# A change to a kernel

A Trainium2 kernel in raw Bass. Each change is traced through the code before it is run; then its result is given, and at the end why.

## The inputs

The reference program's inputs, by name, type and shape:

~~~text
x: float32 [32, 256, 128]
adj: float32 [32, 256, 256]
L0_gnn_w_se: float32 [3, 128]
L0_gnn_b_se: float32 [3]
L0_gnn_conv1_w: float32 [128, 128, 1]
L0_gnn_bn1_g: float32 [128]
L0_gnn_bn1_b: float32 [128]
L0_gnn_bn1_m: float32 [128]
L0_gnn_bn1_v: float32 [128]
L0_gnn_conv2_w: float32 [128, 128, 17]
L0_gnn_bn2_g: float32 [128]
L0_gnn_bn2_b: float32 [128]
L0_gnn_bn2_m: float32 [128]
L0_gnn_bn2_v: float32 [128]
L0_gnn_w_msg: float32 [128, 128]
L0_gnn_b_msg: float32 [128]
L0_gnn_w_ih: float32 [384, 256]
L0_gnn_b_ih: float32 [384]
L0_gnn_w_hh: float32 [384, 128]
L0_gnn_b_hh: float32 [384]
~~~

## The kernel

This version passes the check below. Parts that the changes do not touch are left out, as marked.

~~~python
from contextlib import ExitStack
import numpy as np
import concourse.bass as bass
from concourse import mybir
ALU = mybir.AluOpType
ACT = mybir.ActivationFunctionType
F32 = mybir.dt.float32
F32R = mybir.dt.float32r
P = 128
B = 32
N = 256
TAPS = 17
PAD = 8
EPS = 1e-5
GB = 8
NG = B // GB
C = GB * N
PH = 4
NI = N // PH
J = (N + 2 * PAD) // PH
JP = PAD // PH
CH = 512
NC = C // CH
MB = N // P
NB = CH // P
TG = TAPS // 4
SL = GB * J
QS = SL // NC
KIND = 16
Q = GB // 4
MW = P + 4
D2, D3, H3, F0, F1, F2, F3, E1, E3 = range(9)
NS = 9
S01, S02, S13, S23, S0123 = range(4, 9)
NSUM = 5
PRODUCTS = [
    (H3, S0123, True), (D2, S02, True), (D3, S13, False),
    (E1, S01, True), (F0, 0, True), (F1, 1, False),
    (E3, S23, False), (F2, 2, False), (F3, 3, False),
]
NP = len(PRODUCTS)
G1, G2, B1, B2, M1, M2, V1, V2, BIR, BIZ, BHR, BHZ, BHN, BIN = range(14)
KNM = 14
NPAR = 15
ISD1, ISD2, SC1, SC2, SH1, SH2, TM1, TM2, BR, BZ, BH, NSC2 = range(12)
NVEC = 12
W1, HHR, HHZ, HHN, ICR, ICZ, ICN, IMR, IMZ, IMN = range(10)
NW = 10
NF = 2
WARM = 14
SQH, SQL = 12, 13
def build(nc, xt_d, xn_d, adj_d, first_d, wsm_d, wcv_d, idn_d, bmsg_d, out_d):
    with ExitStack() as ctx:
        def sb(name, shape, dt=F32):
            return ctx.enter_context(nc.sbuf_tensor(name, shape, dt))
        def sem(name):
            return ctx.enter_context(nc.semaphore(name))
        x = sb("x", [P, C])
        xr = sb("xr", [P, 4, CH])
        xs, r = xr[:, 0:2, :], xr[:, 2:4, :]
        x_hi, x_lo = sb("x_hi", [P, C], F32R), sb("x_lo", [P, C], F32R)
        xn = sb("xn", [P, C // P, P])
        adj = sb("adj", [P, 2, 2, MB, N])
        H = sb("H", [P, PH, SL])
        EF = sb("EF", [P, 2, 10, QS])
# ... lines 66 to 69 left out
        w_hi, w_lo = w_hl[:, 0], w_hl[:, 1]
        first = sb("first", [P, P + MW + NPAR])
        w_first, wm, cst = first[:, 0:P], first[:, P:P + MW], first[:, P + MW:]
# ... lines 73 to 76 left out
        S = sb("S", [P, Q, MB, 4, 4])
        sq3, sq, sqn = sb("sq3", [P, MB * 4, 3]), sb("sq", [P, MB * 4, 1]), sb("sqn", [P, MB * 4, 1])
        U = sb("U", [P, 2, MB, 4, 32], F32R)
        LR = sb("LR", [P, 2, N], F32R)
# ... lines 81 to 84 left out
        A = [z[:, 0], r[:, 0], z[:, 1], r[:, 1]]
# ... lines 86 to 104 left out
        bank = [ctx.enter_context(nc.psum_tensor(f"bank{i}", [P, CH], F32)) for i in range(8)]
        conv1_bank = bank[0]
# ... lines 107 to 114 left out
        conv1_first_bank = [bank[0], bank[2], bank[3], bank[4]]
        lr_first_bank = [bank[5], bank[0]]
        msg_first_bank = [bank[1], bank[0], bank[2], bank[3]]
        x_loaded = [sem(f"x_loaded{k}") for k in range(NC)]
        xs_loaded = [sem(f"xs_loaded{s}") for s in range(2)]
# ... lines 120 to 123 left out
        first_loaded, gatesw_loaded = sem("first_loaded"), sem("gatesw_loaded")
        warm_ready = sem("warm_ready")
        pconst_ready, eps_added, pool_step = sem("pconst_ready"), sem("eps_added"), sem("pool_step")
        vec_ready, setup_step = sem("vec_ready"), sem("setup_step")
        whi_ready, small_ready, gatesw_ready = sem("whi_ready"), sem("small_ready"), sem("gatesw_ready")
        tapsum_ready, cwhi_ready, cw_ready = sem("tapsum_ready"), sem("cwhi_ready"), sem("cw_ready")
        xhi_ready, x_ready = sem("xhi_ready"), sem("x_ready")
        conv1_done, h_ready = sem("conv1_done"), sem("h_ready")
# ... lines 132 to 137 left out
        h3hi_ready, h3_ready = sem("h3hi_ready"), sem("h3_ready")
# ... lines 139 to 153 left out
        block = ctx.enter_context(nc.Block())
        def chunk(t, k):
            return t[:, k * CH:(k + 1) * CH]
        def nodes(t, b, mb):
            return t[:, b * N + mb * P:b * N + (mb + 1) * P]
        def both_blocks(bank):
            return bank[:, 0:MB * MW].rearrange("p (m c) -> p m c", m=MB)
        def part(t, s, k):
            return t[:, s, k * QS:(k + 1) * QS]
        def phase(t, c):
            return t[:, :].rearrange("p (b c i) -> p c b i", b=GB, c=PH)[:, c]
        def inner(c):
            return H[:, c, :].rearrange("p (b j) -> p b j", b=GB)[:, :, JP:JP + NI]
        def grid(t):
            return t.rearrange("p (b i) -> p b i", b=GB)
        def odd_e(k):
            return EF[:, k % 2, 0:4, :].rearrange("p (a two) j -> p a two j", two=2)[:, :, 1, :]
        def f32(ap):
            return ap.bitcast(F32)
        @block.sync
        def _(sp):
            def load_x(g, k):
                sp.dma_start(chunk(x, k), xt_d[g, :, k * CH:(k + 1) * CH]).then_inc(x_loaded[k], 16)
            def load_xs(g, k):
                sp.dma_start(xs[:, k % 2], xt_d[g, :, k * CH:(k + 1) * CH]).then_inc(xs_loaded[k % 2], 16)
            def load_xn(g, k):
                sp.dma_start(xn[:, NB * k:NB * k + NB, :],
                             xn_d[g, :, NB * k:NB * k + NB, :]).then_inc(xn_loaded[k], 16)
            def load_adj(g, pair):
                sp.dma_start(adj[:, pair % 2], adj_d[g, pair]).then_inc(adj_loaded[pair % 2], 16)
            def store(g, k):
                sp.wait_ge(out_ready, 4 * g + k + 1)
                sp.dma_start(out_d[g, :, NB * k:NB * k + NB, :],
                             xn[:, NB * k:NB * k + NB, :]).then_inc(out_stored[k], 16)
            def store_last(g):
                def rows(a, b):
                    return out_d[g, :, a:b, :], xn[:, a:b, :]
                sp.wait_ge(out_ready, 4 * g + 1)
                sp.dma_start(*rows(0, NB)).then_inc(out_stored[0], 16)
                for k in (1, 2):
                    sp.wait_ge(act_out_ready, k)
                    sp.dma_start(*rows(NB * k, NB * k + NB)).then_inc(out_stored[k], 16)
                k = NC - 1
                sp.wait_ge(out_ready, 4 * g + 2)
                sp.dma_start(*rows(NB * k, NB * k + 2)).then_inc(out_stored[k], 16)
                sp.wait_ge(act_out_ready, 3)
                sp.dma_start(*rows(NB * k + 2, NB * k + NB)).then_inc(out_stored[k], 16)
            def load_adj_late(g, pair):
                sp.wait_ge(a_ready, 8 * g + 2 * pair - 2)
                load_adj(g, pair)
            sp.dma_start(first[:, :], first_d[:, :]).then_inc(first_loaded, 16)
            sp.dma_start(bmsg, bmsg_d[:, :]).then_inc(bias_loaded, 16)
            sp.dma_start(taps[:, :, :], wcv_d[:, 0:TAPS - 1, :]).then_inc(taps_loaded, 16)
# ... lines 207 to 249 left out
            with sp.Fori(0, NG - 2) as g:
                group(g, True)
            group(NG - 2, False)
            store_last(NG - 1)
            for k in range(NC):
                sp.wait_ge(out_stored[k], 16 * NG + (16 if k == NC - 1 else 0))
        @block.tensor
        def _(pe):
            def mm(out, lhs, rhs, start=False, stop=False):
                return nc.tensor.matmul(out, lhs, rhs, start=start, stop=stop, skip_group_check=True)
            def three(out, w_h, w_l, v_h, v_l, start, stop):
                mm(out, w_h, v_h, start=start)
                mm(out, w_h, v_l)
                return mm(out, w_l, v_h, stop=stop)
            def conv1(g, k, first=False):
                pe.wait_ge(x_ready, 4 * g + k + 1)
                if k >= 1 and not first:
                    pe.wait_ge(h_ready, 4 * g + k)
                out = conv1_first_bank[k] if first else conv1_bank
                three(out[:, :], w_hi[:, W1, :], w_lo[:, W1, :], chunk(x_hi, k), chunk(x_lo, k),
                      True, True).then_inc(conv1_done, 1)
            def messages(g, b, first=False):
                if first and b >= 4:
                    pe.wait_ge(msg_ready, b - 3)
                elif first and b >= 1:
                    pe.wait_ge(h_ready, b)
                elif b >= 2:
                    pe.wait_ge(msg_ready, 8 * g + b - 1)
                out, k = both_blocks(msg_first_bank[b % 4] if first else msg_bank[b % 2]), b // 2
                src = xr[:, k] if first else xs[:, k % 2]
                rows = bmsg_r[:, :].rearrange("p (o d) -> p o d", o=1).broadcast_to([P, MB, MW])
                mm(out, ones_r[:, :], rows, start=True)
                for mb in range(MB):
                    at = (b % 2) * N + mb * P
                    last = mm(out[:, mb], src[:, at:at + P], wm[:, :], stop=(mb == MB - 1))
                last.then_inc(msg_done, 1)
            def turn_rows(g, q, first=False):
                pe.wait_ge(rows_ready, 2 * g + q + 1)
                out = (lr_first_bank if first else lr_bank)[q]
                for i in range(2):
                    for mb in range(MB):
                        last = nc.tensor.transpose(out[:, i * N + mb * P:i * N + (mb + 1) * P],
                                                   f32(U[:, i, mb]).rearrange("p b k -> p (b k)"), idn[:, :])
                last.then_inc(lr_done, 1)
            def distances(g, q, first=False):
                pe.wait_ge(lr_ready, 2 * g + q + 1)
                if q == 1:
# ... lines 297 to 306 left out
            def gather(g, b, first):
                pair = b // 2
                pe.wait_ge(a_ready, 8 * g + b + 1)
                if b == 0:
                    pe.wait_ge(lr_ready, 2 * g + (1 if first else 2))
                elif b == 2:
                    if first:
# ... lines 314 to 375 left out
            def mix_stage(g, first):
                for n in range(NP):
                    conv2(g, n, first)
                    if first:
                        first_between(n)
                    elif n == 0:
                        turn(g - 1, NC - 1, False)
                        pe.wait_ge(z_ready, 4 * g)
                        pe.wait_ge(hn_ready, 4 * g)
                        pe.wait_ge(narg_ready, 4 * g)
                        distances(g, 0)
                        pe.wait_ge(msg_ready, 8 * g + 7)
                        turn_rows(g, 1)
                    if n == 3 and not first:
                        distances(g, 1)
                    if n >= 1 and not first:
                        gather(g, n - 1, first)
            def gates(g, k, last):
                xk, mk, ck = ((chunk(a, k), chunk(b, k)) for a, b in ((x_hi, x_lo), (m_hi, m_lo), (c_hi, c_lo)))
                def part(out, w, v, start=False, stop=False):
                    return three(out[:, :], w_hi[:, w, :], w_lo[:, w, :], v[0], v[1], start, stop)
                if k >= 1:
# ... lines 398 to 428 left out
            def turn(g, k, last):
                pe.wait_ge(f_ready, 4 * g + k + 1)
                if k == 2 and not last:
                    pe.wait_ge(lr_ready, 2 * g + 3)
                elif k in (1, 2):
                    pe.wait_ge(y_ready, 4 * g + k)
                elif k == NC - 1 and not last:
                    pe.wait_ge(h_ready, 4 * g + 8)
                for j in range(NB):
                    turned = nc.tensor.transpose(turn_bank[k][:, j * P:(j + 1) * P],
                                                 r[:, k % 2, j * P:(j + 1) * P], idn[:, :])
                turned.then_inc(turn_done, 1)
            def gates_final(g):
                k = NC - 1
                xk, mk, ck = ((chunk(a, k), chunk(b, k)) for a, b in ((x_hi, x_lo), (m_hi, m_lo), (c_hi, c_lo)))
                def part(out, w, v, start=False, stop=False):
                    return three(out[:, :], w_hi[:, w, :], w_lo[:, w, :], v[0], v[1], start, stop)
                pe.wait_ge(r_ready, 4 * g + k)
# ... lines 447 to 459 left out
            def turn_final(g):
                k = NC - 1
                for h in range(2):
                    pe.wait_ge(f_ready, 4 * g + k + 1 + h)
                    for j in range(2 * h, 2 * h + 2):
                        turned = nc.tensor.transpose(turn_final_bank[h][:, j * P:(j + 1) * P],
                                                     r[:, k % 2, j * P:(j + 1) * P], idn[:, :])
                    turned.then_inc(turn_done, 1)
            def gru_stage(g, last):
                for k in range(NC):
                    if last and k == NC - 1:
                        gates_final(g)
                        turn_final(g)
                    else:
                        gates(g, k, last)
                        if k >= 1:
                            turn(g, k - 1, last)
                    if not last:
                        messages(g + 1, 2 * k)
                        messages(g + 1, 2 * k + 1)
            def warm(n):
                for _ in range(n):
                    mm(bank[7][:, :], ones_r[:, :], ones_r[:, :].rearrange("p (o d) -> p o d", o=1).broadcast_to([P, 4, P]),
                       start=True, stop=True)
            pe.wait_ge(warm_ready, 2)
            warm(WARM)
            pe.wait_ge(small_ready, 1)
            for k in range(NC):
                conv1(0, k, True)
            pe.wait_ge(small_ready, 2)
            for b in range(4):
                messages(0, b, True)
            mix_stage(0, True)
            pe.wait_ge(gatesw_ready, 1)
            with pe.Fori(0, NG - 1) as g:
                gru_stage(g, False)
                mix_stage(g + 1, False)
            gru_stage(NG - 1, True)
        @block.scalar
        def _(act):
            def v(c):
                return vec[:, c:c + 1]
            def split_x(g, k, first):
                if first:
                    act.wait_ge(xs_loaded[min(k, 1)], 16)
                    src = xr[:, k]
                else:
                    act.wait_ge(xs_loaded[k % 2], 32 * g + 16 * (k // 2))
                    src = xs[:, k % 2]
                    act.wait_ge(gx_done, 4 * g + k - 3)
                nc.scalar.activation(chunk(x_hi, k), src, ACT.Copy).then_inc(xhi_ready, 1)
            def relu1(g, k, first=False):
                act.wait_ge(conv1_done, 4 * g + k + 1)
                src = (conv1_first_bank[k] if first else conv1_bank)[:, :].rearrange("p (b c i) -> p b c i", b=2, c=PH)
                dst = H[:, :, :].rearrange("p c (b j) -> p b c j", b=GB)[:, 2 * k:2 * k + 2, :, JP:JP + NI]
                nc.scalar.activation(dst, src, ACT.Relu, bias=v(SH1), scale=v(SC1)).then_inc(h_ready, 1)
            def message(g, b, first=False):
                act.wait_ge(msg_done, 8 * g + b + 1)
                out = both_blocks(msg_first_bank[b % 4] if first else msg_bank[b % 2])
                nc.scalar.activation(msg[:, b], out[:, :, 0:P], ACT.Relu)
                nc.scalar.activation(S[:, b // 4, :, b % 4, :], out[:, :, P:MW], ACT.Copy).then_inc(msg_ready, 1)
            def operands(g, q, first=False):
                act.wait_ge(lr_done, 2 * g + q + 1)
                if q == 1:
                    act.wait_ge(dist_done, 8 * g + 4)
                src = (lr_first_bank if first else lr_bank)[q]
                nc.scalar.activation(LR[:, :, :], src[:, :].rearrange("p (i n) -> p i n", i=2),
                                     ACT.Copy).then_inc(lr_ready, 1)
            def weights(g, b):
                act.wait_ge(dist_done, 8 * g + b + 1)
                if b >= 4:
                    act.wait_ge(nmp_done, 8 * g + b - 3)
                nc.scalar.activation(A[b % 4], dist_bank[b % 4][:, :], ACT.Exp).then_inc(exp_ready, 1)
            def sums_hi(g, pair):
                act.wait_ge(nmp_done, 8 * g + 2 * pair + 2)
                nc.scalar.activation(chunk(m_hi, pair), nmp_bank[pair % 2][:, :], ACT.Copy).then_inc(mhi_ready, 1)
            def h3_hi(g, k):
                act.wait_ge(h_ready, 4 * g + k + 1)
                nc.scalar.activation(part(V_hi, H3, k), part(H, 3, k), ACT.Copy).then_inc(h3hi_ready, 1)
            def d_hi(g, k):
                act.wait_ge(d_ready, 4 * g + k + 1)
                nc.scalar.activation(V_hi[:, D2:D3 + 1, k * QS:(k + 1) * QS], EF[:, k % 2, 8:10, :],
                                     ACT.Copy).then_inc(vahi_ready, 1)
            def slot_high(slot, src, done, n):
                act.wait_ge(done, n)
                nc.scalar.activation(V_hi[:, slot, :], src, ACT.Copy).then_inc(slot_hi, 1)
            def late_hi(g, k):
                act.wait_ge(ef_ready, 4 * g + k - 3)
                nc.scalar.activation(V_hi[:, F0:F3 + 1, k * QS:(k + 1) * QS], EF[:, k % 2, 4:8, :], ACT.Copy)
                nc.scalar.activation(V_hi[:, E1:E3 + 1, k * QS:(k + 1) * QS], odd_e(k), ACT.Copy).then_inc(vbhi_ready, 1)
            def shared(g, j, first):
                act.wait_ge(conv2_done, NP * g + 3 * j + 1)
                if j == 2:
                    act.wait_ge(prod_used, 6 * g + 2)
                if first and j == 0:
                    act.wait_ge(cw_ready, 2)
                src, dst = conv2_bank[(3 * j) % 2][:, :], (S_first if first else S_later)[j]
                nc.scalar.activation(dst, src, ACT.Identity,
                                     bias=(v(SH2) if j == 0 else 0.0), scale=v(SC2)).then_inc(s_ready, 1)
            def relu2(g, c):
                act.wait_ge(t_ready, 4 * g + c + 1)
                nc.scalar.activation(phase(c_hi, c), inner(c), ACT.Relu).then_inc(chi_ready, 1)
            def mix_stage(g, first):
                if first:
                    slot_high(E1, E_all[:, 1], elow_ready, 1)
                    shared(g, 0, first)
                    slot_high(F0, F_one, slot_diff, 1)
                    operands(0, 0, True)
                    tap_hi(0)
                    tap_hi(1)
                    act.wait_ge(hhr_ready, 1)
                    weights(g, 0)
                    weights(g, 1)
                    slot_high(F1, F_one, slot_diff, 2)
                    weights(g, 2)
                    weights(g, 3)
                    sum_hi(3)
                    slot_high(E3, E_all[:, 3], ehigh_ready, 1)
                    shared(g, 1, first)
                    operands(g, 1, True)
                    tap_hi(2)
                    slot_high(F2, F_one, slot_diff, 3)
                    tap_hi(3)
                    weights(g, 4)
                    sums_hi(g, 0)
                    weights(g, 5)
                    slot_high(F3, F_one, slot_diff, 4)
                    sums_hi(g, 1)
                else:
                    late_hi(g, 2)
                    weights(g, 0)
                    weights(g, 1)
                    late_hi(g, 3)
                    shared(g, 0, first)
                    operands(g, 1)
                    weights(g, 2)
                    weights(g, 3)
                    sums_hi(g, 0)
                    shared(g, 1, first)
                    weights(g, 4)
                    sums_hi(g, 1)
                    weights(g, 5)
                relu2(g, 0)
                weights(g, 6)
                shared(g, 2, first)
                relu2(g, 1)
                weights(g, 7)
                if first:
                    gates_hi()
                sums_hi(g, 2)
                relu2(g, 2)
                sums_hi(g, 3)
                relu2(g, 3)
            def normalise(g, k, js=range(NB)):
                act.wait_ge(shift_ready, k)
                for j in js:
                    n = NB * k + j
                    last = nc.scalar.activation(xn[:, n, :], xn[:, n, :], ACT.Identity, bias=shift[:, k, j:j + 1],
                                                scale=rstd[:, n:n + 1])
                last.then_inc(act_out_ready, 1)
            def gru_stage(g, last):
                for k in range(NC):
                    final = last and k == NC - 1
                    if not last:
                        split_x(g + 1, k, False)
                        if k == NC - 1:
                            operands(g + 1, 0)
                    act.wait_ge(rhn_done, 4 * g + k + 1)
                    nc.scalar.activation(r[:, k % 2, :], r_bank[:, :], ACT.Tanh, bias=v(BR), scale=0.5).then_inc(r_ready, 1)
                    nc.scalar.activation(hn[:, k % 2, :], hn_bank[:, :], ACT.Identity, bias=v(BH),
                                         scale=0.5).then_inc(hn_ready, 1)
                    if not last and k in (1, 2):
                        late_hi(g + 1, k - 1)
                    if not last:
                        relu1(g + 1, k)
                        h3_hi(g + 1, k)
                    if not final:
                        act.wait_ge(z_done, 4 * g + k + 1)
                        nc.scalar.activation(z[:, k % 2, :], z_bank[:, :], ACT.Tanh, bias=v(BZ),
                                             scale=0.5).then_inc(z_ready, 1)
                    act.wait_ge(narg_ready, 4 * g + k + 1)
                    nc.scalar.activation(hn[:, k % 2, :], hn[:, k % 2, :], ACT.Tanh,
                                         bias=cst[:, BIN:BIN + 1]).then_inc(n_ready, 1)
                    if not last:
                        message(g + 1, 2 * k)
                        d_hi(g + 1, k)
                        message(g + 1, 2 * k + 1)
                    if final:
                        act.wait_ge(z_done, 4 * g + k + 1)
                        for h in range(2):
                            half = slice(h * N, (h + 1) * N)
                            nc.scalar.activation(z[:, k % 2, half], z_bank[:, half], ACT.Tanh, bias=v(BZ),
                                                 scale=0.5).then_inc(z_ready, 1)
                        normalise(g, 1)
                        normalise(g, 2)
                        normalise(g, 3, (2, 3))
            act.dma_start(xr[:, 0], xt_d[0, :, 0:CH]).then_inc(xs_loaded[0], 16)
            rest = xr[:, 1:4, :].rearrange("p k n -> p (k n)")
            act.dma_start(rest, xt_d[0, :, CH:]).then_inc(xs_loaded[1], 16)
            act.wait_ge(first_loaded, 16)
            nc.scalar.activation(w_hi[:, 0, :], w_first, ACT.Copy).then_inc(whi_ready, 1)
            split_x(0, 0, True)
            split_x(0, 1, True)
            sums = cw_hi[:, TAPS:, :].rearrange("p (s g) o -> p s g o", g=TG)
            def sum_hi(s):
                nc.scalar.activation(sums[:, s], tapsum[s], ACT.Copy).then_inc(cwhi_ready, 1)
            def tap_hi(f):
                dst, src = (t[:, 0:TAPS - 1, :].rearrange("p (g k) o -> p g k o", k=4)[:, :, f] for t in (cw_hi, taps))
                nc.scalar.activation(dst, src, ACT.Copy).then_inc(cwhi_ready, 1)
            def gates_hi():
                act.wait_ge(gatesw_loaded, 16)
                nc.scalar.activation(w_hi[:, NF:, :], w_rest.rearrange("p (a b) -> p a b", b=P),
                                     ACT.Copy).then_inc(whi_ready, 1)
            act.wait_ge(bn1_ready, 1)
            relu1(0, 0, True)
            h3_hi(0, 0)
            for k in (1, 2, 3):
                relu1(0, k, True)
            act.wait_ge(tapsum_ready, 1)
            sum_hi(4)
            nc.scalar.activation(cw_hi[:, TAPS - 1:TAPS, :], last_tap, ACT.Copy).then_inc(cwhi_ready, 1)
            for k in (1, 2, 3):
                h3_hi(0, k)
            message(0, 0, True)
            message(0, 1, True)
            act.wait_ge(tapsum_ready, 2)
            sum_hi(1)
            d_hi(0, 0)
            d_hi(0, 1)
            message(0, 2, True)
            message(0, 3, True)
            sum_hi(0)
            d_hi(0, 2)
            d_hi(0, 3)
            act.wait_ge(tapsum_ready, 3)
            sum_hi(2)
            act.wait_ge(hhr_loaded, 16)
            nc.scalar.activation(w_hi[:, 1, :], w_hhr, ACT.Copy).then_inc(whi_ready, 1)
            for b in range(4, 8):
                message(0, b, True)
# ... lines 700 to 706 left out
        def _(pool):
            def rsqrt(dst, src, eps, n):
                shape = [P, dst.shape[1]]
                nc.gpsimd.tensor_tensor(dst, src, eps.broadcast_to(shape), ALU.add).then_inc(eps_added, 1)
                pool.wait_ge(eps_added, n)
                return nc.gpsimd.tensor_tensor(dst, dst, pconst[:, 2:3].broadcast_to(shape), ALU.pow)
            def pair(t, c):
                return t[:, c:c + 2]
            steps = [0]
            def step(dst, a, b, op):
                nc.gpsimd.tensor_tensor(dst, a, b, op).then_inc(pool_step, 1)
                steps[0] += 1
                pool.wait_ge(pool_step, steps[0])
            for c, value in enumerate((EPS, 4.0 * EPS, -0.5, 0.5, -1.0)):
                nc.gpsimd.memset(pconst[:, c:c + 1], value).then_inc(pconst_ready, 1)
            pool.wait_ge(pconst_ready, 5)
            pool.wait_ge(first_loaded, 16)
            rsqrt(pair(vec, ISD1), pair(cst, V1), pconst[:, 0:1], 1).then_inc(eps_added, 1)
            pool.wait_ge(eps_added, 2)
# ... lines 726 to 733 left out
            def chunk_rstd(g, k):
                pool.wait_ge(mv_ready, 4 * g + k + 1)
                rsqrt(rstd[:, NB * k:NB * k + NB], mv[:, NB * k:NB * k + NB, 1], pconst[:, 1:2],
                      4 * g + k + 3).then_inc(rstd_ready, 1)
# ... lines 738 to 743 left out
        def _(dve):
            steps = [0]
            def step(ins):
                steps[0] += 1
                ins.then_inc(setup_step, 1)
                dve.wait_ge(setup_step, steps[0])
            def v(c):
                return vec[:, c:c + 1]
            def con(c, n=P):
                return cst[0:n, c:c + 1]
            TT, TS, STT = nc.vector.tensor_tensor, nc.vector.tensor_scalar, nc.vector.scalar_tensor_tensor
            def setup_small():
                rows = H[:, :, :].rearrange("p c (b j) -> p (c b) j", b=GB)
                nc.vector.memset(f32(ones_r[:, :]), 0.0).then_inc(warm_ready, 1)
                dve.wait_ge(warm_ready, 1)
                nc.vector.memset(f32(ones_r[0:2, :]), 1.0).then_inc(warm_ready, 1)
                nc.vector.memset(rows[:, :, 0:JP], 0.0)
                nc.vector.memset(rows[:, :, JP + NI:J], 0.0)
                nc.vector.memset(f32(U[:, :, :, :, :]), 0.0)
                step(nc.vector.memset(f32(bmsg_r[:, :]), 0.0))
                nc.vector.memset(f32(U[:, 0, :, :, SQH + 2:SQL + 3]), 1.0)
                step(nc.vector.memset(f32(U[:, 1, :, :, SQH:SQL + 1]), 1.0))
                dve.wait_ge(whi_ready, 1)
                TT(w_lo[:, 0, :], w_first, f32(w_hi[:, 0, :]), ALU.subtract).then_inc(small_ready, 1)
            def setup_messages():
                dve.wait_ge(bias_loaded, 16)
                step(nc.vector.tensor_copy(bmsg_r[0:2, :], bmsg))
                dve.wait_ge(first_loaded, 16)
                STT(bmsg_r[0:2, :], f32(bmsg_r[0:2, :]), con(KNM, 2), bmsg, ALU.mult,
                    ALU.add).then_inc(small_ready, 1)
            def setup_bias():
                dve.wait_ge(vec_ready, 1)
                step(TS(v(NSC2), v(SC2), -1.0, None, ALU.mult))
            def setup_sum(i, a, b):
                t = taps[:, :, :].rearrange("p (g k) o -> p g k o", k=4)
                return TT(tapsum[i], t[:, :, a, :], t[:, :, b, :], ALU.add)
            def setup_hhr_lo():
                dve.wait_ge(whi_ready, 2)
                TT(w_lo[:, 1, :], w_hhr, f32(w_hi[:, 1, :]), ALU.subtract).then_inc(hhr_ready, 1)
            def setup_gates_lo():
                dve.wait_ge(whi_ready, 3)
                TT(w_lo[:, NF:, :], w_rest.rearrange("p (a b) -> p a b", b=P), f32(w_hi[:, NF:, :]),
                   ALU.subtract).then_inc(gatesw_ready, 1)
            lo_sums, hi_sums = (c[:, TAPS:, :].rearrange("p (s g) o -> p s g o", g=TG) for c in (cw_lo, cw_hi))
            def setup_sum_lo(s, n):
                dve.wait_ge(cwhi_ready, n)
                return TT(lo_sums[:, s], tapsum[s], f32(hi_sums[:, s]), ALU.subtract)
            def setup_last_tap_lo(n):
                dve.wait_ge(cwhi_ready, n)
                return TT(cw_lo[:, TAPS - 1:TAPS, :], last_tap, f32(cw_hi[:, TAPS - 1:TAPS, :]),
                          ALU.subtract)
            def setup_tap_lo(f, n):
                dve.wait_ge(cwhi_ready, n)
                dst, src, hi = (t[:, 0:TAPS - 1, :].rearrange("p (g k) o -> p g k o", k=4)[:, :, f]
                                for t in (cw_lo, taps, cw_hi))
                return TT(dst, src, f32(hi), ALU.subtract)
            def split_x(g, k, first):
                if not (first and k >= 2):
                    dve.wait_ge(xhi_ready, 4 * g + k + (1 if first else -1))
                src = xr[:, k] if first else xs[:, k % 2]
                TT(chunk(x_lo, k), src, f32(chunk(x_hi, k)), ALU.subtract).then_inc(x_ready, 1)
            def shifted(a, n, q):
                flat = H[:, :, :].rearrange("p a b -> p (a b)")
                at = a * SL + q * QS + 1
                return flat[:, at:at + n * SL].rearrange("p (a b) -> p a b", a=n)[:, :, 0:QS]
            def early_differences(g, k):
                dve.wait_ge(h_ready, 4 * g + k + 1)
                TT(EF[:, k % 2, 8, :], part(H, 2, k), part(H, 3, k), ALU.subtract)
                TT(EF[:, k % 2, 9, :], part(H, 3, k), shifted(0, 1, k)[:, 0], ALU.subtract).then_inc(d_ready, 1)
            def h3_lo(g, k):
                dve.wait_ge(h3hi_ready, 4 * g + k + 1)
                TT(part(V_lo, H3, k), part(H, 3, k), f32(part(V_hi, H3, k)), ALU.subtract).then_inc(h3_ready, 1)
            def d_lo(g, k):
                cols = slice(k * QS, (k + 1) * QS)
                dve.wait_ge(vahi_ready, 4 * g + k + 1)
                TT(V_lo[:, D2:D3 + 1, cols], EF[:, k % 2, 8:10, :], f32(V_hi[:, D2:D3 + 1, cols]),
                   ALU.subtract).then_inc(va_ready, 1)
            def slots_e_low():
                TT(E_all[:, 0:2], H[:, 0:2, :], H[:, 2:4, :], ALU.subtract).then_inc(elow_ready, 1)
            def slots_e_high():
                flat = H[:, :, :].rearrange("p a b -> p (a b)")
                TT(E_all[:, 2:4], H[:, 2:4, :], flat[:, 1:2 * SL + 1].rearrange("p (a b) -> p a b", a=2),
                   ALU.subtract).then_inc(ehigh_ready, 1)
            def slot_f(c, used):
                if c < 2:
                    dve.wait_ge(*((elow_ready, 1), (ehigh_ready, 1))[c])
                if used:
                    dve.wait_ge(slot_lo, used)
                nxt = E_all[:, c + 1] if c < 3 else ef[:, 1:SL + 1]
                TT(F_one, E_all[:, c], nxt, ALU.subtract).then_inc(slot_diff, 1)
            def slot_low(slot, src, n):
                dve.wait_ge(slot_hi, n)
                TT(V_lo[:, slot, :], src, f32(V_hi[:, slot, :]), ALU.subtract).then_inc(slot_lo, 1)
            def late_differences_e(g, k):
                cols = slice(k * QS, (k + 1) * QS)
                TT(EF[:, k % 2, 0:2, :], H[:, 0:2, cols], H[:, 2:4, cols], ALU.subtract)
                TT(EF[:, k % 2, 2:4, :], H[:, 2:4, cols], shifted(0, 2, k), ALU.subtract).then_inc(e_ready, 1)
            def late_differences_f(g, k):
                dve.wait_ge(e_ready, 4 * g + k - 3)
                first_e = EF[:, k % 2, :, :].rearrange("p a b -> p (a b)")[:, 1:QS + 1]
                TT(EF[:, k % 2, 7, :], EF[:, k % 2, 3, :], first_e, ALU.subtract)
                TT(EF[:, k % 2, 4:7, :], EF[:, k % 2, 0:3, :], EF[:, k % 2, 1:4, :], ALU.subtract).then_inc(ef_ready, 1)
            def late_lo(g, k):
                cols = slice(k * QS, (k + 1) * QS)
                dve.wait_ge(vbhi_ready, 4 * g + k - 3)
                TT(V_lo[:, F0:F3 + 1, cols], EF[:, k % 2, 4:8, :], f32(V_hi[:, F0:F3 + 1, cols]), ALU.subtract)
                TT(V_lo[:, E1:E3 + 1, cols], odd_e(k), f32(V_hi[:, E1:E3 + 1, cols]),
                   ALU.subtract).then_inc(vb_ready, 1)
            def rows(g, q, first=False):
                dve.wait_ge(msg_ready, 8 * g + 4 * q + 4)
                if not first or q == 1:
# ... lines 855 to 876 left out
            def mask(g, b):
                if b % 2 == 0:
                    dve.wait_ge(adj_loaded[b // 2 % 2], 32 * g + 16 * (b // 4) + 16)
                dve.wait_ge(exp_ready, 8 * g + b + 1)
                TT(A[b % 4], A[b % 4], adj[:, b // 2 % 2, b % 2].rearrange("p m n -> p (m n)"),
                   ALU.mult).then_inc(a_ready, 1)
            def sums_lo(g, pair):
                dve.wait_ge(mhi_ready, 4 * g + pair + 1)
                TT(chunk(m_lo, pair), nmp_bank[pair % 2][:, :], f32(chunk(m_hi, pair)),
                   ALU.subtract).then_inc(m_ready, 1)
            def product(g, j, side, first):
                n = 3 * j + 1 + side
                dve.wait_ge(s_ready, 3 * g + j + 1)
                dve.wait_ge(conv2_done, NP * g + n + 1)
                if j == 0 and side == 0 and not first:
                    dve.wait_ge(vb_ready, 4 * g)
                P1 = P1_first if first else P1_later
                dst = grid(P1[:, side, :]) if j == 0 else inner(2 * (j - 1) + side)
                src, shr = conv2_bank[n % 2][:, :], (S_first if first else S_later)[j]
                STT(dst, grid(src), v(NSC2 if side else SC2), grid(shr), ALU.mult, ALU.add).then_inc(prod_used, 1)
            def conv_sum(g, c, first):
                j, side = 1 + c // 2, c % 2
                t, p1 = inner(c), grid((P1_first if first else P1_later)[:, side, :])
                dve.wait_ge(prod_used, 6 * g + 2 * j + side + 1)
                if c < 2:
                    TT(t, p1, t, ALU.add).then_inc(t_step, 1)
                    dve.wait_ge(t_step, 4 * g + 2 * c + 1)
                    TT(t, t, phase(x, c), ALU.add).then_inc(t_ready, 1)
                    TT(p1, p1, phase(x, c + 2), ALU.add).then_inc(t_step, 1)
                else:
                    dve.wait_ge(t_step, 4 * g + 2 * (c - 2) + 2)
                    TT(t, p1, t, ALU.subtract).then_inc(t_ready, 1)
            def conv_lo(g, c):
                dve.wait_ge(chi_ready, 4 * g + c + 1)
                STT(phase(c_lo, c), inner(c), 0.0, f32(phase(c_hi, c)), ALU.max, ALU.subtract).then_inc(c_ready, 1)
            def node_rows(k):
                return xn[:, NB * k:NB * k + NB, :]
            def residual(g, k):
                dve.wait_ge(turn_done, 4 * g + k + 1)
                dve.wait_ge(xn_loaded[k], 16 * g + 16)
                STT(node_rows(k), node_rows(k), 4.0, turn_bank[k][:, :].rearrange("p (a d) -> p a d", a=NB), ALU.mult,
                    ALU.add).then_inc(y_ready, 1)
            def norm_stats(g, k):
                dve.wait_ge(y_ready, 4 * g + k + 1)
                for j in range(NB):
                    last = nc.vector.bn_stats(stats[:, NB * k + j, :], node_rows(k)[:, j, :])
                last.then_inc(stats_ready, 1)
            def norm_mean(k):
                for j in range(NB * k, NB * k + NB):
                    last = nc.vector.bn_aggr(mv[:, j, :], stats[:, j, :])
                last.then_inc(mv_ready, 1)
            def normalise(g, k, js=range(NB)):
                dve.wait_ge(rstd_ready, 4 * g + k + 1)
                for j in js:
                    y, n = node_rows(k)[:, j, :], NB * k + j
                    last = TS(y, y, mv[:, n, 0:1], rstd[:, n:n + 1], ALU.subtract, ALU.mult)
                last.then_inc(out_ready, 1)
            def norm_shift(g, k):
                at = slice(NB * k, NB * k + NB)
                dve.wait_ge(rstd_ready, 4 * g + k + 1)
                STT(shift[:, k, :], mv[:, at, 0], -1.0, rstd[:, at], ALU.mult, ALU.mult).then_inc(shift_ready, 1)
            def final_chunk(g):
# ... lines 939 to 949 left out
                dve.wait_ge(n_ready, 4 * g + k + 1)
                TT(rk, chunk(x, k), hk, ALU.subtract).then_inc(diff_ready, 1)
                dve.wait_ge(stats_ready, 4 * g + k)
                norm_mean(k - 1)
# ... lines 954 to 958 left out
                for h in range(2):
# ... lines 960 to 963 left out
                    src = turn_final_bank[h][:, h * N:(h + 1) * N].rearrange("p (a d) -> p a d", a=2)
                    STT(rows, rows, 4.0, src, ALU.mult, ALU.add).then_inc(y_ready, 1)
                norm_shift(g, k - 1)
                for h in range(2):
# ... lines 968 to 975 left out
            def mix_stage(g, prev):
                def norm(what, *args):
                    if prev is not None:
                        what(*args)
                def stats_done(k):
                    norm(lambda: dve.wait_ge(stats_ready, 4 * prev + k + 1))
                first = prev is None
                def late_differences(k):
                    late_differences_e(g, k)
                    late_differences_f(g, k)
# ... lines 986 to 1041 left out
                for k in range(NC):
                    dve.wait_ge(x_loaded[k], 16 * g + 16)
                conv_sum(g, 0, first)
                norm(normalise, prev, 2)
                sums_lo(g, 1)
                product(g, 1, 1, first)
                mask(g, 5)
                if first:
                    slot_low(F3, F_one, 6)
                    setup_tap_lo(3, 10).then_inc(cw_ready, 1)
                conv_sum(g, 1, first)
                conv_lo(g, 0)
                mask(g, 6)
                norm(normalise, prev, 3)
                sums_lo(g, 2)
                conv_lo(g, 1)
                product(g, 2, 0, first)
                mask(g, 7)
                if first:
                    setup_gates_lo()
                conv_sum(g, 2, first)
                conv_lo(g, 2)
                product(g, 2, 1, first)
                conv_sum(g, 3, first)
                sums_lo(g, 3)
                conv_lo(g, 3)
            def gru_stage(g, last):
                for k in range(NC):
                    if last and k == NC - 1:
                        final_chunk(g)
                        continue
                    rk, zk, hk = r[:, k % 2, :], z[:, k % 2, :], hn[:, k % 2, :]
                    if last and k == 2:
                        normalise(g, 0)
                    if not last and k == 0:
                        split_x(g + 1, 0, False)
                    if not last and k == 2:
                        rows(g + 1, 0)
                    dve.wait_ge(r_ready, 4 * g + k + 1)
                    dve.wait_ge(hn_ready, 4 * g + k + 1)
                    STT(hk, rk, 1.0, hk, ALU.add, ALU.mult).then_inc(gated_ready, 1)
                    if not last and k in (1, 2):
                        late_lo(g + 1, k - 1)
                    if not last and k == NC - 1:
                        early_differences(g + 1, k)
                        h3_lo(g + 1, k)
                    dve.wait_ge(gated_ready, 4 * g + k + 1)
                    dve.wait_ge(in_done, 4 * g + k + 1)
                    TT(hk, hk, in_bank[:, :], ALU.add).then_inc(narg_ready, 1)
                    if k >= 1:
                        residual(g, k - 1)
                    if not last and k < NC - 1:
                        early_differences(g + 1, k)
                        h3_lo(g + 1, k)
                    dve.wait_ge(n_ready, 4 * g + k + 1)
                    TT(rk, chunk(x, k), hk, ALU.subtract).then_inc(diff_ready, 1)
                    if not last and k < 2:
                        late_differences_e(g + 1, k)
                    dve.wait_ge(diff_ready, 4 * g + k + 1)
                    dve.wait_ge(z_ready, 4 * g + k + 1)
                    STT(rk, zk, -1.0, rk, ALU.add, ALU.mult).then_inc(f_ready, 1)
                    if last and k >= 1:
                        norm_stats(g, k - 1)
                        dve.wait_ge(stats_ready, 4 * g + k)
                        norm_mean(k - 1)
                    if not last:
                        if k < 2:
                            late_differences_f(g + 1, k)
                        if k < NC - 1:
                            split_x(g + 1, k + 1, False)
                        d_lo(g + 1, k)
            setup_small()
            split_x(0, 0, True)
            dve.wait_ge(xs_loaded[1], 16)
            for k in (2, 3):
                step(nc.vector.tensor_copy(chunk(x_hi, k), xr[:, k]))
            for k in (1, 2, 3):
                split_x(0, k, True)
            setup_messages()
            h3_lo(0, 0)
            dve.wait_ge(taps_loaded, 32)
            setup_sum(0, 0, 1)
            step(setup_sum(3, 2, 3))
            TT(tapsum[4], tapsum[0], tapsum[3], ALU.add).then_inc(tapsum_ready, 1)
            setup_sum(1, 0, 2).then_inc(tapsum_ready, 1)
            setup_sum_lo(4, 1)
            setup_last_tap_lo(2).then_inc(cw_ready, 1)
            for k in (1, 2, 3):
                h3_lo(0, k)
            for k in (0, 1):
                early_differences(0, k)
            setup_bias()
            setup_sum_lo(1, 3).then_inc(cw_ready, 1)
            for k in (0, 1):
                d_lo(0, k)
            for k in (2, 3):
                dve.wait_ge(va_ready, k - 1)
                early_differences(0, k)
            setup_sum(2, 1, 3).then_inc(tapsum_ready, 1)
            for k in (2, 3):
                d_lo(0, k)
            setup_sum_lo(2, 5).then_inc(cw_ready, 1)
            dve.wait_ge(va_ready, NC)
# ... lines 1145 to 1150 left out
def constants():
    negate = np.zeros((P, 1), np.float32)
    negate[1, 0] = -1
    return negate, np.eye(P, dtype=np.float32)
def kernel(**inputs):
# ... lines 1156 to 1184 left out
    drams = [nc.dram_tensor(k, v.shape, F32, kind="ExternalInput").ap() for k, v in arrays.items()]
    out = nc.dram_tensor("out_dram", (NG, P, C // P, P), F32, kind="ExternalOutput").ap()
# ... lines 1187 to 1191 left out
~~~

## The check

Each version is built for the chip and then run in the instruction-level simulator with its race detector on. The run must end, and the outputs must be finite and agree with the reference within bounds. A version can fail by a data race, a semaphore race, a deadlock, NaN or inf, wrong values, a read of memory that it has not written, or a refusal by the build. The simulator fills memory that was never written with NaN and refuses most reads of bytes that still belong to an earlier tile. The race detector takes semaphore waits and drains, with what follows from them, as order. Queue order serves between TensorE's matmuls and transposes, except in the row-tile case below; on another engine it does not order a compute instruction's write after an earlier compute instruction's read, whatever the distance. It also counts as data races, when nothing orders them, two engines on one PSUM bank and 32-partition quadrant, reads included; two matmuls from different row tiles of one tiling mode into one bank and quadrant; and two Pool instructions in which different Q7 cores both read or both write the same 16 partitions, the cores being counted from each operand's start partition. A wait on an engine's compute instruction covers its earlier compute instructions. Most reads of SBUF or PSUM bytes last written under another tensor's name are refused, padding included.

## Change 1, to the kernel above

~~~diff
--- before.py
+++ after.py
@@ -47,7 +47,7 @@
 W1, HHR, HHZ, HHN, ICR, ICZ, ICN, IMR, IMZ, IMN = range(10)
 NW = 10
 NF = 2
-WARM = 14
+WARM = 10, 4
 SQH, SQL = 12, 13
 def build(nc, xt_d, xn_d, adj_d, first_d, wsm_d, wcv_d, idn_d, bmsg_d, out_d):
     with ExitStack() as ctx:
@@ -261,12 +261,14 @@
                 mm(out, w_h, v_h, start=start)
                 mm(out, w_h, v_l)
                 return mm(out, w_l, v_h, stop=stop)
-            def conv1(g, k, first=False):
+            def conv1_first(k):
+                pe.wait_ge(xs_loaded[min(k, 1)], 16)
+                mm(conv1_first_bank[k][:, :], w_first, xr[:, k], start=True, stop=True).then_inc(conv1_done, 1)
+            def conv1(g, k):
                 pe.wait_ge(x_ready, 4 * g + k + 1)
-                if k >= 1 and not first:
+                if k >= 1:
                     pe.wait_ge(h_ready, 4 * g + k)
-                out = conv1_first_bank[k] if first else conv1_bank
-                three(out[:, :], w_hi[:, W1, :], w_lo[:, W1, :], chunk(x_hi, k), chunk(x_lo, k),
+                three(conv1_bank[:, :], w_hi[:, W1, :], w_lo[:, W1, :], chunk(x_hi, k), chunk(x_lo, k),
                       True, True).then_inc(conv1_done, 1)
             def messages(g, b, first=False):
                 if first and b >= 4:
@@ -482,15 +484,18 @@
                     mm(bank[7][:, :], ones_r[:, :], ones_r[:, :].rearrange("p (o d) -> p o d", o=1).broadcast_to([P, 4, P]),
                        start=True, stop=True)
             pe.wait_ge(warm_ready, 2)
-            warm(WARM)
-            pe.wait_ge(small_ready, 1)
-            for k in range(NC):
-                conv1(0, k, True)
+            warm(WARM[0])
+            pe.wait_ge(first_loaded, 16)
+            conv1_first(0)
+            warm(WARM[1])
+            for k in (1, 2, 3):
+                conv1_first(k)
             pe.wait_ge(small_ready, 2)
             for b in range(4):
                 messages(0, b, True)
             mix_stage(0, True)
             pe.wait_ge(gatesw_ready, 1)
+            pe.wait_ge(x_ready, NC)
             with pe.Fori(0, NG - 1) as g:
                 gru_stage(g, False)
                 mix_stage(g + 1, False)
@@ -501,8 +506,8 @@
                 return vec[:, c:c + 1]
             def split_x(g, k, first):
                 if first:
-                    act.wait_ge(xs_loaded[min(k, 1)], 16)
-                    src = xr[:, k]
+                    act.wait_ge(x_loaded[k], 16)
+                    src = chunk(x, k)
                 else:
                     act.wait_ge(xs_loaded[k % 2], 32 * g + 16 * (k // 2))
                     src = xs[:, k % 2]
@@ -600,9 +605,15 @@
                     sums_hi(g, 1)
                     weights(g, 5)
                 relu2(g, 0)
+                if first:
+                    split_x(0, 0, True)
+                    split_x(0, 1, True)
                 weights(g, 6)
                 shared(g, 2, first)
                 relu2(g, 1)
+                if first:
+                    split_x(0, 2, True)
+                    split_x(0, 3, True)
                 weights(g, 7)
                 if first:
                     gates_hi()
@@ -658,8 +669,6 @@
             act.dma_start(rest, xt_d[0, :, CH:]).then_inc(xs_loaded[1], 16)
             act.wait_ge(first_loaded, 16)
             nc.scalar.activation(w_hi[:, 0, :], w_first, ACT.Copy).then_inc(whi_ready, 1)
-            split_x(0, 0, True)
-            split_x(0, 1, True)
             sums = cw_hi[:, TAPS:, :].rearrange("p (s g) o -> p s g o", g=TG)
             def sum_hi(s):
                 nc.scalar.activation(sums[:, s], tapsum[s], ACT.Copy).then_inc(cwhi_ready, 1)
@@ -670,16 +679,16 @@
                 act.wait_ge(gatesw_loaded, 16)
                 nc.scalar.activation(w_hi[:, NF:, :], w_rest.rearrange("p (a b) -> p a b", b=P),
                                      ACT.Copy).then_inc(whi_ready, 1)
+            act.wait_ge(warm_ready, 3)
             act.wait_ge(bn1_ready, 1)
             relu1(0, 0, True)
             h3_hi(0, 0)
             for k in (1, 2, 3):
                 relu1(0, k, True)
+                h3_hi(0, k)
             act.wait_ge(tapsum_ready, 1)
             sum_hi(4)
             nc.scalar.activation(cw_hi[:, TAPS - 1:TAPS, :], last_tap, ACT.Copy).then_inc(cwhi_ready, 1)
-            for k in (1, 2, 3):
-                h3_hi(0, k)
             message(0, 0, True)
             message(0, 1, True)
             act.wait_ge(tapsum_ready, 2)
@@ -758,7 +767,7 @@
                 dve.wait_ge(warm_ready, 1)
                 nc.vector.memset(f32(ones_r[0:2, :]), 1.0).then_inc(warm_ready, 1)
                 nc.vector.memset(rows[:, :, 0:JP], 0.0)
-                nc.vector.memset(rows[:, :, JP + NI:J], 0.0)
+                nc.vector.memset(rows[:, :, JP + NI:J], 0.0).then_inc(warm_ready, 1)
                 nc.vector.memset(f32(U[:, :, :, :, :]), 0.0)
                 step(nc.vector.memset(f32(bmsg_r[:, :]), 0.0))
                 nc.vector.memset(f32(U[:, 0, :, :, SQH + 2:SQL + 3]), 1.0)
@@ -798,9 +807,8 @@
                                 for t in (cw_lo, taps, cw_hi))
                 return TT(dst, src, f32(hi), ALU.subtract)
             def split_x(g, k, first):
-                if not (first and k >= 2):
-                    dve.wait_ge(xhi_ready, 4 * g + k + (1 if first else -1))
-                src = xr[:, k] if first else xs[:, k % 2]
+                dve.wait_ge(xhi_ready, 4 * g + k + 1)
+                src = chunk(x, k) if first else xs[:, k % 2]
                 TT(chunk(x_lo, k), src, f32(chunk(x_hi, k)), ALU.subtract).then_inc(x_ready, 1)
             def shifted(a, n, q):
                 flat = H[:, :, :].rearrange("p a b -> p (a b)")
@@ -1051,10 +1059,16 @@
                     setup_tap_lo(3, 10).then_inc(cw_ready, 1)
                 conv_sum(g, 1, first)
                 conv_lo(g, 0)
+                if first:
+                    split_x(0, 0, True)
+                    split_x(0, 1, True)
                 mask(g, 6)
                 norm(normalise, prev, 3)
                 sums_lo(g, 2)
                 conv_lo(g, 1)
+                if first:
+                    split_x(0, 2, True)
+                    split_x(0, 3, True)
                 product(g, 2, 0, first)
                 mask(g, 7)
                 if first:
@@ -1111,25 +1125,20 @@
                             split_x(g + 1, k + 1, False)
                         d_lo(g + 1, k)
             setup_small()
-            split_x(0, 0, True)
-            dve.wait_ge(xs_loaded[1], 16)
-            for k in (2, 3):
-                step(nc.vector.tensor_copy(chunk(x_hi, k), xr[:, k]))
-            for k in (1, 2, 3):
-                split_x(0, k, True)
             setup_messages()
             h3_lo(0, 0)
             dve.wait_ge(taps_loaded, 32)
             setup_sum(0, 0, 1)
             step(setup_sum(3, 2, 3))
             TT(tapsum[4], tapsum[0], tapsum[3], ALU.add).then_inc(tapsum_ready, 1)
+            for k in (1, 2):
+                h3_lo(0, k)
             setup_sum(1, 0, 2).then_inc(tapsum_ready, 1)
+            for k in (0, 1):
+                early_differences(0, k)
+            h3_lo(0, 3)
             setup_sum_lo(4, 1)
             setup_last_tap_lo(2).then_inc(cw_ready, 1)
-            for k in (1, 2, 3):
-                h3_lo(0, k)
-            for k in (0, 1):
-                early_differences(0, k)
             setup_bias()
             setup_sum_lo(1, 3).then_inc(cw_ready, 1)
             for k in (0, 1):
~~~

### Trace

1. The diff, in order.
   - `WARM` becomes `10, 4`.
   - `conv1_first(k)`: one F32 matmul of `w_first` and `xr[:, k]` into `conv1_first_bank` (banks 0, 2, 3, 4), waiting on `xs_loaded`. `conv1` loses its first form.
   - PE start: `first_loaded` replaces `small_ready` 1, the warm matmuls (bank 7) are split, and `x_ready` NC is awaited before the loop.
   - ACT `split_x` first form: source `chunk(x, k)`, wait on `x_loaded[k]`. It runs for all four k, in `mix_stage`.
   - ACT start: two splits removed, `warm_ready` 3 awaited, `h3_hi` placed after each `relu1`.
   - DVE: a third `warm_ready` increment; `split_x` waits `xhi_ready` at 4g+k+1; four splits move into `mix_stage`; the start loses its copies and splits, and `h3_lo` and `early_differences` move.

2. Is the new matmul legal, and are its operands written? `first` and `xr` are both F32, and the output is [128, 512] fp32, which is 2 KiB or one bank. The Trainium skill's TensorE page allows 128×512 moving for all dtypes. `w_first` comes from the `first` DMA (wait 16). For k=0 PE waits `xs_loaded[0]` 16, covering `xr[:, 0]`. For k=1, 2, 3, `min(k, 1)` gives `xs_loaded[1]` 16, the single DMA that fills `xr[:, 1:4]`. `start=True` clears the bits and overwrites, so unwritten PSUM is not added. All operands have a writer ahead.

3. Which orders went with the removed `small_ready` 1 and `x_ready` waits?
   - `ones_r`: `warm_ready` 2 is kept.
   - `bmsg_r`: `small_ready` 2 is kept, and both increments remain (`setup_small`, `setup_messages`).
   - `wm` and `xr` for `messages`: PE has already waited `first_loaded` and both `xs_loaded`.
   - `w_hi[:, 0]` and `w_lo[:, 0]` for `conv1(1, k)`: covered by `small_ready` 2.
   - Pads of `H`: previously ordered before ACT through `x_ready` and PE. Now both row memsets precede the increment to 3, and ACT waits 3 before `relu1` and `h3_hi`. The first increment gives 1, the ones give 2, the second pad memset 3; all three are on DVE in order, so neither threshold can be met by another engine.

4. Do PSUM banks collide? Conv k=0..3 writes banks 0, 2, 3, 4, and the second warm writes bank 7. Message b=0 uses bank 1; b=1 uses bank 0 after `h_ready` 1; b=2 uses bank 2 after 2; b=3 uses bank 3 after 3. Each of these waits is on the `relu1` that emptied that bank. `conv1_done` still rises to 4, matched by `relu1` waits 1..4.

5. Could someone overwrite `xr` while PE reads it? `r` is `xr[:, 2:4]`, and `weights(0, 1)` writes `A[1] = r[:, 0]`, or `xr[:, 2]`. ACT issues `message(0, 4..7)` first, which waits `msg_done` up to 8, and that covers PE's earlier conv and message reads. Deleting the ACT and DVE readers only shortens the list. The DMA write itself is behind PE's `xs_loaded` wait and so behind `msg_done`. The SP lines that reissue `load_xs` are left out; the PE conv reads precede the message reads of the same slots, so ordering on the messages orders them too.

6. Do the new `x` reads see loaded data? ACT waits `x_loaded[k]` 16 and reads `chunk(x, k)`, filled from the same `xt_d[0]` columns as `xr`. DVE reads it too, after its own `x_loaded` loop in `mix_stage` and after `xhi_ready`. The next load of x must follow the `diff_ready` read of `chunk(x, k)`; that DVE read comes after the splits in its queue, and it waits `n_ready` from ACT, which also follows ACT's splits. These reads introduce no later reader than the existing one.

7. Counts. `xhi_ready` for g=0 now gets four ACT increments, and waits are 1, 2, 3, 4. At g=1, k=0 ACT gives the fifth and the wait is 5; at g=NG-1=3, k=3 the wait is 16, the sixteenth increment. `x_ready` reaches 4 in group 0, so `conv1(1, 0)` waiting 5 meets `split_x(1, 0)`. PE waits 4 before `gates(0, 0, ...)` can read `x_hi` and `x_lo`. For group 1 the ACT write of `x_hi` keeps its `gx_done` wait, 4·1+0-3=1.

8. Do the inserted splits form a cycle? ACT puts 0 and 1 after `relu2(g, 0)`, which waits `t_ready` 1; that comes from `conv_sum(g, 0)`, already past all `x_loaded`. DVE's splits 0 and 1 follow `conv_lo(g, 0)`, which already needs `relu2` 0, so they ask only for two more ACT instructions with no DVE dependence. Splits 2 and 3 follow `conv_lo(g, 1)`, which needs `relu2(g, 1)`; ACT's two splits come straight after it. `weights(6)` and `shared(2)` precede that `relu2` in ACT already. PE's `x_ready` 4 comes before `setup_gates_lo` in DVE order, so it adds nothing to `gatesw_ready`. A left-out SP wait on `x_ready` ahead of the pair-3 `adj` load would matter, because splits 2 and 3 now follow `mask(g, 6)`; no printed line shows such a wait.

9. Start reorder. ACT runs relu1/h3_hi pairs 0..3 before waiting `tapsum_ready` 1. SL=544 and QS=136, two images of J=68, so `h3_hi(k)` reads exactly the images `relu1(k)` wrote, after `h_ready` k+1. DVE issues tapsum 4, then `h3_lo` 1 and 2 (needing `h3hi_ready` 3, no dependence on a later DVE instruction), then tapsum 1. It then runs `early_differences` 0 and 1, `h3_lo` 3 and `setup_sum_lo(4, 1)`. ACT reaches `sum_hi(4)` after `tapsum_ready` 1, so `cwhi_ready` 1 arrives. `message(0, 0)` needs only `small_ready` 2 and PE. `d_hi(0, 0)` needs `d_ready` 1, now earlier. The chain ends without a loop.

10. Does `early_differences` read across its chunk? `shifted(0, 1, k)` reaches one column further: for k=1, columns 137..272, and 272 is the left pad of image 4, zeroed. DVE's memsets are behind a later `step` wait. The `tapsum` storage is left out, so a shared location with `EF` or `V_lo` cannot be tested here; printed lines show none.

11. Removed `step` calls: `steps[0]` counts at trace time, so the later DVE waits renumber themselves. The copies into `x_hi` chunks 2 and 3 are replaced by ACT writes in group 0, under the same tensor name.

12. Weighing: no fault follows from the printed lines. The riskiest new access is ACT's `h3_hi` reading `H` pads once the DVE-to-PE chain is gone, and `act.wait_ge(warm_ready, 3)` closes it. The remaining doubt is an unseen SP wait or storage alias. The forecast is that it passes.

Verdict before the run: it passes the check (chance of passing: 85 in 100).

### Result

The version passed the check. It also gave the right result on a Trainium2 chip.

## Why change 1 passed

A near version failed with a data race:

~~~text
RaceCondition: Single-core race (core 0)
READ(H) without proper synchronization with prior op WRITE(H) which is DVE instruction #3, but this READ is only synchronized with DVE instructions through #2.
Prior Instruction I-1640 : DVE Memset out=[dt.float32@H_set:[[2176, 128], [68, 32], [1, 2]]] mode=Const constant=0 
Current Instruction I-1160 : ACT Activation wait:S[h_ready]>=1 out=[dt.float32r@V_hi_set+1088:[[4896, 128], [1, 136]]] in=[dt.float32@H_set+1632:[[2176, 128], [1, 136]], 0, 1, 0] func=ActivationFunctionType.Copy  update:S[h3hi_ready]++1
~~~

From that version to this one:

~~~diff
--- before.py
+++ after.py
@@ -680,4 +680,5 @@
                 nc.scalar.activation(w_hi[:, NF:, :], w_rest.rearrange("p (a b) -> p a b", b=P),
                                      ACT.Copy).then_inc(whi_ready, 1)
+            act.wait_ge(warm_ready, 3)
             act.wait_ge(bn1_ready, 1)
             relu1(0, 0, True)
@@ -767,5 +768,5 @@
                 nc.vector.memset(f32(ones_r[0:2, :]), 1.0).then_inc(warm_ready, 1)
                 nc.vector.memset(rows[:, :, 0:JP], 0.0)
-                nc.vector.memset(rows[:, :, JP + NI:J], 0.0)
+                nc.vector.memset(rows[:, :, JP + NI:J], 0.0).then_inc(warm_ready, 1)
                 nc.vector.memset(f32(U[:, :, :, :, :]), 0.0)
                 step(nc.vector.memset(f32(bmsg_r[:, :]), 0.0))
~~~

The weakest place is `h3_hi(0, 0)`, which reads `part(H, 3, 0)`, pad columns included. `relu1` writes only `JP:JP + NI`; the pads come from two DVE memsets. In the kernel before the change DVE issued them ahead of `split_x`, whose `x_ready` increment PE awaited before `conv1`, and ACT awaited `conv1_done`. That chain ordered the pads. `conv1_first` awaits only `first_loaded` and `xs_loaded`, and PE's remaining DVE wait is `warm_ready` 2, so the chain reaches only the second `ones_r` memset.

The near version's message agrees. I-1160 reads `H_set+1632`, which is 3 × 544, over 136 columns; I-1640 is DVE #3, the left-pad memset (32 rows of 68, 2 elements each); ACT is synchronised "through #2". So `bn1_ready` and `h_ready` did not cover it.

The passing version puts `.then_inc(warm_ready, 1)` on the right-pad memset, DVE #4, and `act.wait_ge(warm_ready, 3)` ahead of `relu1(0, 0, True)`. The deciding rule is the check's, as its text gives it: order comes from semaphore waits and drains, with what follows from them, and a wait on an engine's compute instruction covers its earlier compute instructions, so #3 is covered too. All three increments are DVE's. The near version on a chip: not run.

The trace in hindsight. Step 3 decided it: it named the `H` pads' lost order through `x_ready` and PE, counted the increments 1, 2, 3 and closed the risk with ACT's wait for 3; step 12 named the same access as riskiest. Recounted: SL is 8 × 68 = 544, QS is 136, the last `xhi_ready` wait is 4 · 3 + 3 + 1 = 16, and `shifted(0, 1, 1)` ends at column 272, image 4's left pad. Steps 5, 6, 8 and 10 leaned on left-out lines: SP's reloads of `xs` and `x`, a possible SP wait on `x_ready`, and the storage of `tapsum`. The pass settles these for the simulator; the chip run gave the right result.

To carry over. When a change lets an engine start without a wait it used to make, list everything that wait ordered through other engines, including writes to a different buffer such as padding, and find the new wait that covers each.
